# Attention loop: the P-low subtract divided evenly between Pool and Vector, and the next pair's QK and max chunks re-timed and interleaved with the score and PV matmuls

A Trainium2 kernel in raw Bass, reviewed for correctness before it was run.

## The reference

~~~python
import numpy as np
import jax
import jax.numpy as jnp
def _softmax(x, axis=-1):
    return jax.nn.softmax(x, axis=axis)
def _gelu(x):
    return jax.nn.gelu(x, approximate=True)
def _silu(x):
    return jax.nn.silu(x)
def _sigmoid(x):
    return jax.nn.sigmoid(x)
def _layernorm(x, axis=-1, eps=1e-05):
    m = jnp.mean(x, axis=axis, keepdims=True)
    v = jnp.var(x, axis=axis, keepdims=True)
    return (x - m) / jnp.sqrt(v + eps)
def _scatter_add(tgt, idx, src, axis=0):
    return tgt.at[idx].add(src)
def _segment_sum(src, seg, n):
    return jax.ops.segment_sum(src, seg, n)
kernel_name = 'mk_conv_preact_d2_conv_nchw768_r2_ae757d'
def setup_inputs(seed: int=0):
    np.random.seed(seed)
    _w = jnp.asarray
    def _rec_inputs():
        import jax
        import jax.numpy as jnp
        _gk = jax.random.key(seed)
        x = -0.0001538 + 1 * jax.random.normal(jax.random.fold_in(_gk, 1), (8, 384, 32, 32), jnp.float32)
        return x
    x = _rec_inputs()
    def _L0_conv_setup():
        import jax, jax.numpy as jnp
        import numpy as np
        DIM = 384
        NUM_HEADS = 8
        HEAD_DIM = DIM // NUM_HEADS
        SCALE = HEAD_DIM ** (-0.5)
        key = jax.random.key(seed)
        k1, k2, k3, k4 = jax.random.split(key, 4)
        B, C, H, W = (8, DIM, 32, 32)
        x = jax.random.normal(k1, (B, C, H, W), dtype=jnp.float32)
        w_qkv = jax.random.normal(k2, (3 * DIM, DIM), dtype=jnp.float32) * DIM ** (-0.5)
        w_proj = jax.random.normal(k3, (DIM, DIM), dtype=jnp.float32) * DIM ** (-0.5)
        b_proj = jax.random.normal(k4, (DIM,), dtype=jnp.float32) * 0.02
        return {'x': x, 'w_qkv': w_qkv, 'w_proj': w_proj, 'b_proj': b_proj}
    _L0_conv_all = _L0_conv_setup()
    _L0_conv_in = {k: v for k, v in _L0_conv_all.items() if k in ('w_qkv', 'w_proj', 'b_proj')}
    del _L0_conv_all
    def _L1_conv_setup():
        import jax, jax.numpy as jnp
        import numpy as np
        B, C, H, W = (8, 384, 32, 32)
        CO, KS = (384, 3)
        def _conv(x, w, b):
            y = jax.lax.conv_general_dilated(x, w, (1, 1), [(1, 1), (1, 1)], dimension_numbers=('NCHW', 'OIHW', 'NCHW'))
            return y + b[None, :, None, None]
        def _deform_conv(x, offset, mask, w, b):
            b_, c_, h_, w_ = x.shape
            co, _, kh, kw = w.shape
            K = kh * kw
            off = offset.reshape(b_, K, 2, h_, w_)
            ky = (jnp.arange(K) // kw).astype(x.dtype)
            kx = (jnp.arange(K) % kw).astype(x.dtype)
            py = off[:, :, 0] + (jnp.arange(h_, dtype=x.dtype) - 1.0)[None, None, :, None] + ky[None, :, None, None]
            px = off[:, :, 1] + (jnp.arange(w_, dtype=x.dtype) - 1.0)[None, None, None, :] + kx[None, :, None, None]
            y0 = jnp.floor(py)
            x0 = jnp.floor(px)
            wy1 = py - y0
            wx1 = px - x0
            y0i = y0.astype(jnp.int32)
            x0i = x0.astype(jnp.int32)
            def corner(yi, xi, wt):
                valid = (yi >= 0) & (yi < h_) & (xi >= 0) & (xi < w_)
                yc = jnp.clip(yi, 0, h_ - 1)
                xc = jnp.clip(xi, 0, w_ - 1)
                g = jax.vmap(lambda im, yy, xx: im[:, yy, xx])(x, yc, xc)
                return g * (wt * valid)[:, None]
            p = corner(y0i, x0i, (1.0 - wy1) * (1.0 - wx1) * mask) + corner(y0i, x0i + 1, (1.0 - wy1) * wx1 * mask) + corner(y0i + 1, x0i, wy1 * (1.0 - wx1) * mask) + corner(y0i + 1, x0i + 1, wy1 * wx1 * mask)
            out = jnp.einsum('bckhw,ock->bohw', p, w.reshape(co, c_, K))
            return out + b[None, :, None, None]
        key = jax.random.key(seed)
        ks = jax.random.split(key, 6)
        x = jax.random.normal(ks[0], (B, C, H, W), jnp.float32)
        proj_w = jax.random.normal(ks[1], (CO, C, KS, KS), jnp.float32) * 0.02
        proj_b = jnp.zeros((CO,), jnp.float32)
        off_w = jax.random.normal(ks[2], (2 * KS * KS, C, KS, KS), jnp.float32) * 0.01
        off_b = jax.random.normal(ks[3], (2 * KS * KS,), jnp.float32) * 0.01
        mask_w = jax.random.normal(ks[4], (KS * KS, C, KS, KS), jnp.float32) * 0.01
        mask_b = jax.random.normal(ks[5], (KS * KS,), jnp.float32) * 0.01
        gamma = jnp.ones((CO,), jnp.float32)
        beta = jnp.zeros((CO,), jnp.float32)
        return {'x': x, 'proj_w': proj_w, 'proj_b': proj_b, 'off_w': off_w, 'off_b': off_b, 'mask_w': mask_w, 'mask_b': mask_b, 'gamma': gamma, 'beta': beta}
    _L1_conv_all = _L1_conv_setup()
    _L1_conv_in = {k: v for k, v in _L1_conv_all.items() if k in ('proj_w', 'proj_b', 'off_w', 'off_b', 'mask_w', 'mask_b', 'gamma', 'beta')}
    del _L1_conv_all
    return {'x': x, 'L0_conv_w_qkv': _L0_conv_in['w_qkv'], 'L0_conv_w_proj': _L0_conv_in['w_proj'], 'L0_conv_b_proj': _L0_conv_in['b_proj'], 'L1_conv_proj_w': _L1_conv_in['proj_w'], 'L1_conv_proj_b': _L1_conv_in['proj_b'], 'L1_conv_off_w': _L1_conv_in['off_w'], 'L1_conv_off_b': _L1_conv_in['off_b'], 'L1_conv_mask_w': _L1_conv_in['mask_w'], 'L1_conv_mask_b': _L1_conv_in['mask_b'], 'L1_conv_gamma': _L1_conv_in['gamma'], 'L1_conv_beta': _L1_conv_in['beta']}
def reference(x, L0_conv_w_qkv, L0_conv_w_proj, L0_conv_b_proj, L1_conv_proj_w, L1_conv_proj_b, L1_conv_off_w, L1_conv_off_b, L1_conv_mask_w, L1_conv_mask_b, L1_conv_gamma, L1_conv_beta):
    import jax
    import jax.numpy as jnp
    def _L0_conv_ref(x, w_qkv, w_proj, b_proj):
        import jax, jax.numpy as jnp
        import numpy as np
        DIM = 384
        NUM_HEADS = 8
        HEAD_DIM = DIM // NUM_HEADS
        SCALE = HEAD_DIM ** (-0.5)
        B, C, H, W = x.shape
        N = H * W
        nh, hd = (NUM_HEADS, HEAD_DIM)
        tokens = x.reshape(B, C, N).transpose(0, 2, 1)
        qkv = tokens @ w_qkv.T
        qkv = qkv.reshape(B, N, 3, nh, hd).transpose(2, 0, 3, 1, 4)
        q, k, v = (qkv[0], qkv[1], qkv[2])
        attn = jnp.einsum('bhnd,bhmd->bhnm', q, k) * SCALE
        attn = jax.nn.softmax(attn, axis=-1)
        out = jnp.einsum('bhnm,bhmd->bhnd', attn, v)
        out = out.transpose(0, 2, 1, 3).reshape(B, N, C)
        out = out @ w_proj.T + b_proj
        return out.transpose(0, 2, 1).reshape(B, C, H, W)
    def _L1_conv_ref(x, proj_w, proj_b, off_w, off_b, mask_w, mask_b, gamma, beta):
        import jax, jax.numpy as jnp
        import numpy as np
        B, C, H, W = (8, 384, 32, 32)
        CO, KS = (384, 3)
        def _conv(x, w, b):
            y = jax.lax.conv_general_dilated(x, w, (1, 1), [(1, 1), (1, 1)], dimension_numbers=('NCHW', 'OIHW', 'NCHW'))
            return y + b[None, :, None, None]
        def _deform_conv(x, offset, mask, w, b):
            b_, c_, h_, w_ = x.shape
            co, _, kh, kw = w.shape
            K = kh * kw
            off = offset.reshape(b_, K, 2, h_, w_)
            ky = (jnp.arange(K) // kw).astype(x.dtype)
            kx = (jnp.arange(K) % kw).astype(x.dtype)
            py = off[:, :, 0] + (jnp.arange(h_, dtype=x.dtype) - 1.0)[None, None, :, None] + ky[None, :, None, None]
            px = off[:, :, 1] + (jnp.arange(w_, dtype=x.dtype) - 1.0)[None, None, None, :] + kx[None, :, None, None]
            y0 = jnp.floor(py)
            x0 = jnp.floor(px)
            wy1 = py - y0
            wx1 = px - x0
            y0i = y0.astype(jnp.int32)
            x0i = x0.astype(jnp.int32)
            def corner(yi, xi, wt):
                valid = (yi >= 0) & (yi < h_) & (xi >= 0) & (xi < w_)
                yc = jnp.clip(yi, 0, h_ - 1)
                xc = jnp.clip(xi, 0, w_ - 1)
                g = jax.vmap(lambda im, yy, xx: im[:, yy, xx])(x, yc, xc)
                return g * (wt * valid)[:, None]
            p = corner(y0i, x0i, (1.0 - wy1) * (1.0 - wx1) * mask) + corner(y0i, x0i + 1, (1.0 - wy1) * wx1 * mask) + corner(y0i + 1, x0i, wy1 * (1.0 - wx1) * mask) + corner(y0i + 1, x0i + 1, wy1 * wx1 * mask)
            out = jnp.einsum('bckhw,ock->bohw', p, w.reshape(co, c_, K))
            return out + b[None, :, None, None]
        h, w = (x.shape[-2], x.shape[-1])
        max_off = float(min(h, w) // 4)
        offset = jnp.clip(_conv(x, off_w, off_b), -max_off, max_off)
        mask = 2.0 * jax.nn.sigmoid(_conv(x, mask_w, mask_b))
        y = _deform_conv(x, offset, mask, proj_w, proj_b)
        mean = y.mean(axis=(0, 2, 3))
        var = y.var(axis=(0, 2, 3))
        yn = (y - mean[None, :, None, None]) * jax.lax.rsqrt(var + 1e-05)[None, :, None, None]
        yn = yn * gamma[None, :, None, None] + beta[None, :, None, None]
        return jax.nn.gelu(yn, approximate=False)
    def _gn(v, G=32, eps=1e-05):
        B_, C_, H_, W_ = v.shape
        g = v.reshape(B_, G, C_ // G, H_, W_)
        m = jnp.mean(g, axis=(2, 3, 4), keepdims=True)
        s = jnp.var(g, axis=(2, 3, 4), keepdims=True)
        return ((g - m) / jnp.sqrt(s + eps)).reshape(v.shape)
    def _ln_c(v, eps=1e-06):
        m = jnp.mean(v, axis=1, keepdims=True)
        s = jnp.var(v, axis=1, keepdims=True)
        return (v - m) / jnp.sqrt(s + eps)
    def _ln_t(v, eps=1e-05):
        m = jnp.mean(v, axis=-1, keepdims=True)
        s = jnp.var(v, axis=-1, keepdims=True)
        return (v - m) / jnp.sqrt(s + eps)
    def _to_tokens(v):
        B_, C_, H_, W_ = v.shape
        return v.reshape(B_, C_, H_ * W_).transpose(0, 2, 1)
    def _from_tokens(t, like):
        B_, C_, H_, W_ = like.shape
        return t.transpose(0, 2, 1).reshape(B_, C_, H_, W_)
    x = x + _L0_conv_ref(_gn(x), L0_conv_w_qkv, L0_conv_w_proj, L0_conv_b_proj)
    x = x + _L1_conv_ref(_gn(x), L1_conv_proj_w, L1_conv_proj_b, L1_conv_off_w, L1_conv_off_b, L1_conv_mask_w, L1_conv_mask_b, L1_conv_gamma, L1_conv_beta)
    return x
_drawn_inputs = setup_inputs
def setup_inputs(seed=0):
    import zlib
    import numpy as np
    out = dict(_drawn_inputs(seed))
    spreads = {'L1_conv_proj_b': (0.0, 0.8), 'L1_conv_gamma': (1.0, 0.2), 'L1_conv_beta': (0.0, 0.1)}
    factors = {'L0_conv_b_proj': 2.715, 'L1_conv_off_b': 3.239}
    for name, (base, spread) in spreads.items():
        noise = np.random.default_rng([zlib.crc32(name.encode()), seed]).standard_normal(out[name].shape)
        drawn = base * np.exp(spread * noise) if base else spread * noise
        out[name] = jnp.asarray(drawn.astype(out[name].dtype))
    for name, factor in factors.items():
        out[name] = (out[name] * factor).astype(out[name].dtype)
    return out
~~~

## The kernel before

This version passed the check below.

Parts that the change does not touch are left out, as marked.

~~~python
import concourse.bass as bass
from concourse import mybir
from contextlib import ExitStack
import numpy as np
BATCH, CH, HW, PIX = 8, 384, 32, 1024
PART = 128
CT = CH // PART
HEADS, HD = 8, 48
PAIRS = HEADS // 2
HEAD_B = 64
PAIR_ROWS = HEAD_B + HD
GN_GROUPS = 32
GN_EPS, BN_EPS = 1e-5, 1e-5
TAPS = 9
MAX_OFF = HW // 4
OFF_CH = 3 * TAPS
ROWS = OFF_CH + 1
LO_ROW = 32
HALF = 512
QT = PIX // PART
TILE_ROWS = HW // QT
VCOL = 2 * HD + 1
SCALE = HD ** -0.5
W_SCALE = 256.0
W_UN = 1.0 / W_SCALE
MAX_ROW, MAX_UNIT = HD, 16.0
PAD = HW + 2
MCOLS = (TILE_ROWS + 2 * MAX_OFF) * HW
def tap_segments(j, ky):
    first = max(0, TILE_ROWS * j + 1 - ky - MAX_OFF)
    last = min(HW - 1, TILE_ROWS * j + TILE_ROWS + MAX_OFF - ky)
    lo, hi = first * HW, (last + 1) * HW
    segs = []
    if lo < HALF:
        segs.append((lo, min(hi, HALF)))
    if hi > HALF:
        segs.append((max(lo, HALF), hi))
    return segs
def chunk_schedule():
    pre = [("gn", 0, "D")]
    pre += [(("v", n), 0, "AD") for n in range(QT)]
    def pair_prep(i):
        out = [(("qk", i, w, h), 0, "AD") for w in range(2) for h in range(2)]
        out += [(("max", i, n), 0, "D") for n in range(4 * QT)]
        return out + [(("maxT", i), 0, "A")]
    for i in range(PAIRS):
        pre += pair_prep(i)
    pre += [(("oT", t, h), 0, "AD") for t in range(CT) for h in range(2)]
    pre += [(("proj", t, h), 0, "D") for t in range(CT) for h in range(2)]
    pre += [("gn2", 0, "D")]
    pre += [(("conv", h), 0, "A") for h in range(2)]
    pre += [(("comb", h), 0, "D") for h in range(2)]
    prep = [(("pos", h), "A") for h in range(2)] + [(("mask", h), "D") for h in range(2)] \
        + [(("hx", h), "A") for h in range(2)]
    pre += [(("pre",) + n, 0, r) for n, r in prep]
    tail = [(("next", "hy", 0), 0, "D"), (("next", "z"), 0, "AD")]
    pre += tail
    loop = []
    for ky in range(3):
        nky = (ky + 1) % 3
        for j in range(QT):
            last = j == QT - 1
            hj, hky = (0, nky) if last else (j + 1, ky)
            for n, _ in enumerate(tap_segments(hj, hky)):
                loop.append((("hy", ky, j, n), 0, "D"))
            loop.append((("z", ky, j), 0, "AD"))
            for n, r in PREP_AT.get(j, []):
                loop.append((("prep", ky) + n, 0, r))
    return pre, loop
PREP_AT = {0: [(("pos", 0), "A")], 1: [(("pos", 1), "A")], 2: [(("mask", 0), "D")], 3: [(("mask", 1), "D")],
           4: [(("hx", 0), "A")], 5: [(("hx", 1), "A")]}
PRE, LOOP = chunk_schedule()
if len(PRE) % 2:
    PRE = [("skip", 0, "")] + PRE
if len(LOOP) % 2:
    raise ValueError("loop's chunks must pair up")
INDEX = {n: g for g, (n, _, _) in enumerate(PRE)}
LINDEX = {n: g for g, (n, _, _) in enumerate(LOOP)}
NPRE, NLOOP = len(PRE), len(LOOP)
KX = 3
def reads(table, upto, who):
    return sum(who in r for _, _, r in table[:upto])
PRE_A, PRE_D = reads(PRE, NPRE, "A"), reads(PRE, NPRE, "D")
LOOP_A, LOOP_D = reads(LOOP, NLOOP, "A"), reads(LOOP, NLOOP, "D")
NSKIP = sum(n == "skip" for n, _, _ in PRE)
PER_FULL = NPRE - NSKIP + KX * NLOOP
PER_A, PER_D = PRE_A + KX * LOOP_A, PRE_D + KX * LOOP_D
STEPS = HEADS * QT
TAP_STEPS = TAPS * QT
POOL_STEPS = [s for s in range(STEPS) if s % 4 == 1]
DVE_STEPS = [s for s in range(STEPS) if s % 4 != 1]
NEXT_AT = [[("qk", 0, 0)], [("qk", 0, 1)], [("qk", 1, 0)], [("qk", 1, 1)]] + [[] for _ in range(12)]
_n = 0
for _s, _k in zip(range(4, 14), (4, 4, 3, 3, 3, 3, 3, 3, 3, 3)):
    NEXT_AT[_s] = [("max", _n + q) for q in range(_k)]
    _n += _k
NEXT_AT[15] = [("maxT",)]
def next_chunks(i, s16):
    if i + 1 >= PAIRS:
        return []
    return [(n[0], i + 1) + n[1:] for n in NEXT_AT[s16]]
DVE_LINKS = 60
PRE_SEGS = len(tap_segments(0, 0))
LOOP_SEGS = sum(n[0] == "hy" for n, _, _ in LOOP)
PER_SEGS = PRE_SEGS + KX * LOOP_SEGS
PER_SAMPLED = TAP_STEPS + 1
def build(nc, x, wqk, wv, wp, wd, wc, bias_p, bias_c, bias_d, gamma, beta, c16, c32, out, x1_d, y_d):
    fp32, fp16, bf16 = mybir.dt.float32, mybir.dt.float16, mybir.dt.bfloat16
    ALU, ACT, AX = mybir.AluOpType, mybir.ActivationFunctionType, mybir.AxisListType
    ctx = ExitStack()
    with ctx:
        def sb(name, shape, dt):
            return ctx.enter_context(nc.sbuf_tensor(name, shape, dt))
        def sem(name):
            return ctx.enter_context(nc.semaphore(name))
        X1 = sb("X1", [128, CT, PIX], fp32)
        XN = sb("XN", [128, CT, PIX], fp32)
        XHL = sb("XHL", [128, 2, CT, PIX], fp16)
        XP = sb("XP", [128, 2, CT, PAD, PAD], fp16)
        QS = sb("QS", [128, 2, 2, PIX], fp16)
        KS = sb("KS", [128, 2, 2, PIX], fp16)
        KL = sb("KL", [128, 2, 2, PIX], fp16)
        VS = sb("VS", [128, QT, HEADS, VCOL + 1], fp16)
        P32 = sb("P32", [128, 3, PIX], fp32)
        PL = sb("PL", [128, 3, PIX], fp16)
        TAPW = CT * CH
        WALL = sb("WALL", [128, (2 * TAPS + 2) * TAPW], fp16)
        WQK = sb("WQK", [128, 2, CT, 2 * PAIRS, PAIR_ROWS], fp16)
        WP = sb("WP", [128, 2, CT, CH], fp16)
        WC = sb("WC", [128, CT * TAPS, 2 * OFF_CH], fp16)
        C16 = sb("C16", [128, 29 * 128 + PIX], fp16)
        C32 = sb("C32", [128, 128 + 128 + ROWS + 8], fp32)
        BIAS = sb("BIAS", [128, 4, CT], fp32)
        CBIAS = sb("CBIAS", [128, 1], fp32)
        MXP = sb("MXP", [128, 2 * QT, 2], fp32)
        MX = sb("MX", [128, 2 * QT], fp32)
        MR = sb("MR", [2 * QT, 128], fp16)
        OLO = sb("OLO", [128, 2, 4, HD], fp32)
        OSUM = sb("OSUM", [128, 2, 4, HD], fp32)
        ORS = sb("ORS", [128, 2, 4], fp32)
        ST6 = sb("ST6", [128, 6, 6], fp32)
        MV = sb("MV", [128, 2], fp32)
        GM = sb("GM", [128, 8], fp32)
        BST = sb("BST", [128, CT, 2 * BATCH, 6], fp32)
        BMV = sb("BMV", [128, CT, 2], fp32)
        BSC = sb("BSC", [128, 4, CT], fp32)
        CV = P32[:, 0, :]
        POSM = P32[:, 1, :]
        PTMP = P32[:, 2, :]
        POSS = sb("POSS", [128, PIX], fp16)
        TV = P32
        H16 = PL[:, 0, :]
        HL = sb("HL", [128, 3, PIX], fp16)
        HX = VS[:, :, :, :].rearrange("p a h c -> p (a h c)")[:, 0:6 * PIX].bitcast(fp32).rearrange("p (k n) -> p k n", k=3)
        M32 = sb("M32", [128, 2, MCOLS], fp32)
        MHL = sb("MHL", [128, 2, 2, MCOLS], fp16)
        ZHL = sb("ZHL", [128, 2, 2, CH], fp16)
        WDH, WDL, WVO = 0, TAPS * TAPW, 2 * TAPS * TAPW
        SELP, SELM, SELY, SELX, BASE = 0, 1280, 2560, 3584, 3712
        IDENT, GMAT, CMB, COL = C32[:, 0:128], C32[:, 128:256], C32[:, 256:256 + ROWS], 256 + ROWS
        IS_POS, TWO_MASK, NEG_POS, NEG_LO, MHALF = [C32[:, COL + n:COL + n + 1] for n in range(5)]
        G = [ctx.enter_context(nc.psum_tensor(f"G{n}", [128, HALF], fp32)) for n in range(2)]
        R6 = ctx.enter_context(nc.psum_tensor("R6", [128, 6, HALF], fp32))
        ST = [R6[:, 2 * n:2 * n + 2, :].rearrange("p a n -> p (a n)") for n in range(2)]
        O = [R6[:, 4 + n, 0:4 * VCOL] for n in range(2)]
# ... lines 166 to 190 left out
        p_low_pool = sem("p_low_pool")
        pv_done = sem("pv_done")
        o_low = sem("o_low")
        o_norm = sem("o_norm")
# ... lines 195 to 216 left out
        for t in range(CT):
            n = 2 * PAIRS * 2 * HD
            dst = [[WQK[:, hl, t, :, half * HEAD_B:half * HEAD_B + HD] for hl in range(2)] for half in range(2)]
            pieces.append((wqk[:, t * n:(t + 1) * n], n, dst))
        pieces.append((wv, TAPW, [[WALL[:, WVO + hl * TAPW:WVO + (hl + 1) * TAPW] for hl in range(2)]]))
        pieces.append((wp, TAPW, [[WP[:, hl, :, :].rearrange("p t n -> p (t n)") for hl in range(2)]]))
        pieces.append((wc, CT * TAPS * OFF_CH, [[WC[:, :, hl * OFF_CH:(hl + 1) * OFF_CH] for hl in range(2)]]))
        for n in range(TAPS // 1):
            pieces.append((wd[:, n * TAPW:(n + 1) * TAPW], TAPW,
                           [[WALL[:, o + n * TAPW:o + (n + 1) * TAPW] for o in (WDH, WDL)]]))
        def staged(n, k):
            src, cols, dst = pieces[n]
            s = stage[n % 2][:, 0:cols]
            if len(dst) == 2:
                return s.rearrange("p (m a d) -> p m a d", a=2, d=HD)[:, :, k, :]
            if dst[0][0].shape[1:] != s.shape[1:]:
                return s.rearrange("p (m d) -> p m d", d=OFF_CH)
            return s
        NP = len(pieces)
# ... lines 236 to 241 left out
        ON = XN[:, :, :].rearrange("p t n -> p (t n)").rearrange("p (q c) -> p q c", q=QT)
        def high_view(s):
            return P32[:, s % 3, :].bitcast(bf16).rearrange("p (n two) -> p n two", two=2)[:, :, 1]
        def full_at(name, b):
# ... lines 246 to 252 left out
        def _(sp):
# ... lines 254 to 271 left out
            def batch(b):
                for i in range(PAIRS):
                    sp.wait_ge(act_read, act_at(("maxT", i), b))
                    for hd in range(2):
                        sp.dma_start(QS[MAX_ROW:MAX_ROW + 1, i % 2, hd, :],
# ... lines 277 to 296 left out
        def _(pool):
# ... lines 298 to 303 left out
            with pool.Fori(0, BATCH) as b:
                for g in range(2):
# ... lines 306 to 309 left out
                    if g == 0:
                        pool.memset(VS[:, :, :, 2 * HD:2 * HD + 1], 1.0).then_inc(ones_ready, 1)
                        for t in range(CT):
                            pool.wait_ge(xn_ready, b * 6 + t + 1)
                            pool.tensor_tensor(X1[:, t, :], X1[:, t, :], BIAS[:, 0, t:t + 1].to_broadcast([128, PIX]),
                                               ALU.add).then_inc(x_biased, 1)
                        for s in POOL_STEPS:
                            pool.wait_ge(p_exp, b * STEPS + s + 1)
                            pool.tensor_tensor(PL[:, s % 3, :], P32[:, s % 3, :], high_view(s),
                                               ALU.subtract).then_inc(p_low_pool, 1)
                    else:
# ... lines 321 to 335 left out
        def _(act):
# ... lines 337 to 343 left out
            with act.Fori(0, BATCH) as b:
# ... lines 345 to 347 left out
                def norm(g):
# ... lines 349 to 352 left out
                    if g == 1:
                        for t in range(CT):
                            act.wait_ge(xn_ready, b * 6 + 3 + t + 1)
                            act.activation(XP[:, 0, t, 1:HW + 1, 1:HW + 1],
                                           XN[:, t, :].rearrange("p (h w) -> p h w", w=HW),
                                           ACT.Copy).then_inc(xph_ready, 1)
                def extra(name):
                    if name[0] == "qk":
                        _, i, w, h = name
                        ps = chunk(name)
                        cols = slice(h * HALF, (h + 1) * HALF)
                        dst = (QS, KS)[w]
                        for hd in range(2):
                            r = hd * HEAD_B
                            for o in ((r,), (r, HEAD_B - r))[w]:
                                last = act.activation(dst[o:o + HD, i % 2, hd, cols], ps[r:r + HD, :],
                                                      ACT.Copy, scale=W_UN)
                        last.then_inc(act_read, 1)
                    if name[0] == "maxT":
                        ps = chunk(name)
                        if name[1] > 0:
# ... lines 374 to 377 left out
                for n in range(QT):
                    ps = chunk(("v", n))
                    act.activation(VS[:, n, :, HD:2 * HD], ps[:, 0:CH].rearrange("p (h d) -> p h d", d=HD),
                                   ACT.Copy, scale=W_UN).then_inc(act_read, 1)
                for name in [("qk", 0, w, h) for w in range(2) for h in range(2)] + [("maxT", 0)]:
                    extra(name)
                for s in range(STEPS + 2):
                    i, s16 = divmod(s, 2 * QT)
                    if s < STEPS:
                        act.wait_ge(scores_full, b * STEPS + s + 1)
                        if s >= 3:
                            act.wait_ge(pv_done, b * STEPS + s - 2)
                        act.activation(P32[:, s % 3, :], ST[s % 2], ACT.Exp, scale=SCALE).then_inc(p_exp, 1)
                        for name in next_chunks(i, s16):
                            extra(name)
                    if s >= 2 and (s - 2) % QT == QT - 1:
                        act.wait_ge(pv_done, b * STEPS + s - 1)
                        for k in range(2):
                            act.activation(OLO[:, k, :, :], O[k].rearrange("p (q d) -> p q d", d=VCOL)[:, :, 0:HD],
                                           ACT.Copy).then_inc(o_low, 1)
                for t in range(CT):
# ... lines 399 to 479 left out
        def _(dve):
# ... lines 481 to 487 left out
            with dve.Fori(0, BATCH) as b:
# ... lines 489 to 496 left out
                def norm(g):
# ... lines 498 to 504 left out
                                             ALU.mult, ALU.add).then_inc(gn_stats, 1)
                    name = ("gn", "gn2")[g]
                    dve.tensor_copy(GM[:, 0:2], chunk(name)[:, 0:2]).then_inc(dve_read, 1)
                    dve.wait_ge(dve_read, dve_at(name, b))
                    link(dve.scalar_tensor_tensor(GM[:, 2:3], GM[:, 0:1], GM[:, 0:1], GM[:, 1:2],
                                                  ALU.mult, ALU.subtract))
                    dve.tensor_scalar(GM[:, 3:4], GM[:, 2:3], -1.0, GN_EPS, ALU.mult, ALU.add).then_inc(gn_var, 1)
                    dve.wait_ge(gn_rstd, b * 2 + g + 1)
                    dve.scalar_tensor_tensor(GM[:, 5:6], GM[:, 0:1], -1.0, GM[:, 4:5],
                                             ALU.mult, ALU.mult).then_inc(gn_shift, 1)
                    for t in range(CT):
                        dve.wait_ge(xn_ready, b * 6 + 3 * g + t + 1)
                        link(dve.tensor_copy(XHL[:, 0, t, :], XN[:, t, :]))
                        dve.tensor_tensor(XHL[:, 1, t, :], XN[:, t, :], XHL[:, 0, t, :],
                                          ALU.subtract).then_inc(x_split, 1)
                def extra(name):
                    ps = chunk(name) if name[0] != "maxT" else None
                    if name[0] == "qk":
                        _, i, w, h = name
                        cols = slice(h * HALF, (h + 1) * HALF)
                        dve.wait_ge(act_read, act_at(name, b))
                        for hd in range(2):
                            r = hd * HEAD_B
                            o = (HEAD_B - r, r)[w]
                            high, low = (QS, KS)[w], (QS, KL)[w]
                            last = dve.scalar_tensor_tensor(low[o:o + HD, i % 2, hd, cols], ps[r:r + HD, :], W_UN,
                                                            high[r:r + HD, i % 2, hd, cols], ALU.mult, ALU.subtract)
                        last.then_inc(dve_read, 1)
                    if name[0] == "max":
                        n = name[2]
                        dve.reduce_max(MXP[:, n // 2, n % 2:n % 2 + 1], ps[:, :], AX.X).then_inc(dve_read, 1)
                        if n == 4 * QT - 1:
                            dve.wait_ge(dve_read, dve_at(name, b))
                            dve.reduce_max(MX[:, :], MXP[:, :, :], AX.X).then_inc(max_ready, 1)
                dve.wait_ge(x_in, b * 16 + 16)
                norm(0)
                for n in range(QT):
                    ps = chunk(("v", n))
                    dve.wait_ge(act_read, act_at(("v", n), b))
                    dve.scalar_tensor_tensor(VS[:, n, :, 0:HD], ps[:, 0:CH].rearrange("p (h d) -> p h d", d=HD), W_UN,
                                             VS[:, n, :, HD:2 * HD], ALU.mult, ALU.subtract).then_inc(dve_read, 1)
                for name, _, _ in PRE[INDEX[("qk", 0, 0, 0)]:INDEX[("maxT", 0)]]:
                    extra(name)
                for s in range(STEPS + 2):
                    i, s16 = divmod(s, 2 * QT)
                    if s in DVE_STEPS:
                        dve.wait_ge(p_exp, b * STEPS + s + 1)
                        dve.tensor_tensor(PL[:, s % 3, :], P32[:, s % 3, :], high_view(s),
                                          ALU.subtract).then_inc(p_low_dve, 1)
                    if s < STEPS:
                        for name in next_chunks(i, s16):
                            extra(name)
                    if s >= 2 and (s - 2) % QT == QT - 1:
                        head = (s - 2) // QT
                        for k in range(2):
                            ov = O[k].rearrange("p (q d) -> p q d", d=VCOL)
                            dve.wait_ge(o_low, b * 2 * HEADS + 2 * head + k + 1)
                            dve.reciprocal(ORS[:, k, :], ov[:, :, 2 * HD])
                            link(dve.tensor_tensor(OSUM[:, k, :, :], ov[:, :, HD:2 * HD], OLO[:, k, :, :], ALU.add))
                            dve.tensor_tensor(ON[:, 4 * k:4 * k + 4, head * HD:(head + 1) * HD], OSUM[:, k, :, :],
                                              ORS[:, k, :].unsqueeze(2).to_broadcast([128, 4, HD]),
                                              ALU.mult).then_inc(o_norm, 1)
                for t in range(CT):
                    for h in range(2):
                        ps = chunk(("oT", t, h))
                        dve.wait_ge(act_read, act_at(("oT", t, h), b))
                        dve.tensor_tensor(XHL[:, 1, t, h * HALF:(h + 1) * HALF], ps[:, :],
                                          XHL[:, 0, t, h * HALF:(h + 1) * HALF], ALU.subtract).then_inc(dve_read, 1)
                dve.wait_ge(x_biased, b * 3 + 3)
                for t in range(CT):
                    for h in range(2):
                        cols = slice(h * HALF, (h + 1) * HALF)
                        dve.scalar_tensor_tensor(X1[:, t, cols], chunk(("proj", t, h))[:, :], W_UN, X1[:, t, cols],
                                                 ALU.mult, ALU.add).then_inc(dve_read, 1)
                dve.wait_ge(dve_read, dve_at(("proj", CT - 1, 1), b))
                norm(1)
                for h in range(2):
                    cols = slice(h * HALF, (h + 1) * HALF)
                    dve.tensor_scalar(POSM[0:ROWS, cols], chunk(("comb", h))[0:ROWS, :], CBIAS[0:ROWS, :], -80.0,
                                      ALU.add, ALU.max).then_inc(dve_read, 1)
                for h in range(2):
                    cols = slice(h * HALF, (h + 1) * HALF)
                    dve.wait_ge(dve_read, dve_at(("comb", h), b))
                    link(dve.tensor_scalar(CV[0:ROWS, cols], POSM[0:ROWS, cols], -float(MAX_OFF), float(MAX_OFF),
                                           ALU.max, ALU.min))
                    link(dve.scalar_tensor_tensor(CV[0:ROWS, cols], CV[0:ROWS, cols], IS_POS[0:ROWS, :],
                                                  C16[0:ROWS, BASE + h * HALF:BASE + (h + 1) * HALF], ALU.mult, ALU.add))
                    dve.wait_ge(z_exp, b * 2 + h + 1)
                    link(dve.tensor_scalar_add(PTMP[0:ROWS, cols], PTMP[0:ROWS, cols], 1.0))
                    link(dve.reciprocal(PTMP[0:ROWS, cols], PTMP[0:ROWS, cols]))
                    link(dve.scalar_tensor_tensor(POSM[0:ROWS, cols], PTMP[0:ROWS, cols], TWO_MASK[0:ROWS, :],
                                                  CV[0:ROWS, cols], ALU.mult, ALU.add))
                    link(dve.tensor_copy(POSS[0:ROWS, cols], POSM[0:ROWS, cols]))
                    dve.tensor_tensor(POSS[LO_ROW:LO_ROW + ROWS, cols], POSM[0:ROWS, cols], POSS[0:ROWS, cols],
                                      ALU.subtract).then_inc(pos_ready, 1)
                def hat_halves(ps, h, buf, read_count, hat_count, wait_link):
                    cols = slice(h * HALF, (h + 1) * HALF)
# ... lines 602 to 700 left out
        def _(pe):
# ... lines 702 to 704 left out
            with pe.Fori(0, BATCH) as b:
# ... lines 706 to 708 left out
                        who = PRE[g - 2][2]
                        if "A" in who:
                            pe.wait_ge(act_read, b * PER_A + reads(PRE, g - 1, "A"))
                        if "D" in who:
                            pe.wait_ge(dve_read, b * PER_D + reads(PRE, g - 1, "D"))
                    return G[g % 2]
                def products(out, operands):
                    for n, (l, r) in enumerate(operands):
                        last = pe.matmul(out, l, r, start=(n == 0), stop=(n == len(operands) - 1))
                    return last
                def norm(g):
                    pe.wait_ge(gn_stats, b * 2 + g + 1)
                    out = bank(("gn", "gn2")[g])
                    pe.matmul(out[:, 0:2], GMAT, MV[:, :], start=True, stop=True).then_inc(chunk_full, 1)
                def extra(name):
                    if name[0] == "qk":
                        _, i, w, h = name
                        cols = slice(h * HALF, (h + 1) * HALF)
                        out = bank(name)
                        products(out[0:PAIR_ROWS, :],
                                 [(WQK[:, wp_, t, 2 * i + w, :], XHL[:, xp_, t, cols])
                                  for t in range(CT) for wp_, xp_ in ((0, 0), (0, 1), (1, 0))]).then_inc(chunk_full, 1)
                    if name[0] == "max":
                        _, i, n = name
                        hd, q, h = n // (2 * QT), n // 2 % QT, n % 2
                        if n == 0:
                            pe.wait_ge(dve_read, dve_at(("qk", i, 1, 1), b))
                        out = bank(name)
                        pe.matmul(out[:, :], QS[0:PAIR_ROWS, i % 2, hd, q * 128:(q + 1) * 128],
                                  KS[0:PAIR_ROWS, i % 2, hd, h * HALF:(h + 1) * HALF],
                                  start=True, stop=True).then_inc(chunk_full, 1)
                    if name[0] == "maxT":
                        pe.wait_ge(max_ready, b * PAIRS + name[1] + 1)
                        out = bank(name)
                        pe.transpose(out[0:2 * QT, 0:128], MX[:, :], IDENT).then_inc(chunk_full, 1)
                norm(0)
                for n in range(QT):
                    if n == 0:
                        pe.wait_ge(x_split, b * 6 + 3)
                    out = bank(("v", n))
                    wv_ = [WALL[:, WVO + a * TAPW:WVO + (a + 1) * TAPW].rearrange("p (t c) -> p t c", t=CT) for a in range(2)]
                    products(out[:, 0:CH], [(XHL[:, xp_, t, n * 128:(n + 1) * 128], wv_[wp_][:, t, :])
                                            for t in range(CT) for xp_, wp_ in ((0, 0), (0, 1), (1, 0))]).then_inc(chunk_full, 1)
                for name, _, _ in PRE[INDEX[("qk", 0, 0, 0)]:INDEX[("maxT", 0)] + 1]:
                    extra(name)
                def pv(s):
                    head, kt = divmod(s, QT)
                    if s in POOL_STEPS:
                        pe.wait_ge(p_low_pool, b * len(POOL_STEPS) + POOL_STEPS.index(s) + 1)
                    else:
                        pe.wait_ge(p_low_dve, b * len(DVE_STEPS) + DVE_STEPS.index(s) + 1)
                    if s == 0:
                        pe.wait_ge(ones_ready, b + 1)
                    if kt == 0 and head > 0:
                        pe.wait_ge(o_norm, b * 2 * HEADS + 2 * head)
                    for q in range(QT):
                        ov = O[q // 4].rearrange("p (q d) -> p q d", d=VCOL)[:, q % 4, :]
                        pe.matmul(ov, high_view(s)[:, q * 128:(q + 1) * 128], VS[:, kt, head, 0:VCOL],
                                  start=(kt == 0 and q % 4 == 0), stop=False, skip_group_check=True)
                        last = pe.matmul(ov[:, HD:VCOL], PL[:, s % 3, q * 128:(q + 1) * 128],
                                         VS[:, kt, head, HD:VCOL], start=False, stop=(kt == QT - 1),
                                         skip_group_check=True)
                    last.then_inc(pv_done, 1)
                for s in range(STEPS + 2):
                    i, s16 = divmod(s, 2 * QT)
                    if s < STEPS:
                        hd, kt = divmod(s16, QT)
                        if s16 == 0:
                            pe.wait_ge(maxrow_in, b * 32 * PAIRS + 32 * (i + 1))
                        if s >= 2:
                            pe.wait_ge(p_exp, b * STEPS + s - 1)
                        for h in range(2):
                            cols = slice(h * HALF, (h + 1) * HALF)
                            out = ST[s % 2][:, cols]
                            pe.matmul(out, KS[0:PAIR_ROWS, i % 2, hd, kt * 128:(kt + 1) * 128],
                                      QS[0:PAIR_ROWS, i % 2, hd, cols], start=True, stop=False)
                            last = pe.matmul(out, KL[0:PAIR_ROWS, i % 2, hd, kt * 128:(kt + 1) * 128],
                                             QS[0:PAIR_ROWS, i % 2, hd, cols], start=False, stop=True)
                        last.then_inc(scores_full, 1)
                        for name in next_chunks(i, s16):
                            extra(name)
                    if s >= 2:
                        pv(s - 2)
                pe.wait_ge(o_norm, b * 2 * HEADS + 2 * HEADS)
                for t in range(CT):
                    for h in range(2):
                        out = bank(("oT", t, h))
                        for q in range(4):
                            last = pe.transpose(out[:, q * 128:(q + 1) * 128], ON[:, 4 * h + q, t * 128:(t + 1) * 128], IDENT)
                        last.then_inc(chunk_full, 1)
                pe.wait_ge(dve_read, dve_at(("oT", CT - 1, 1), b))
                for t in range(CT):
                    for h in range(2):
                        out = bank(("proj", t, h))
                        products(out[:, :], [(WP[:, wp_, k, t * 128:(t + 1) * 128], XHL[:, xp_, k, h * HALF:(h + 1) * HALF])
                                             for k in range(CT) for wp_, xp_ in ((0, 0), (0, 1), (1, 0))]).then_inc(chunk_full, 1)
                norm(1)
                pe.wait_ge(xph_ready, b * 3 + 3)
                pe.wait_ge(xpl_ready, b * 3 + 3)
                for h in range(2):
                    out = bank(("conv", h))
                    terms = [(t, kx * 3 + ky, a) for a in range(2) for t in range(CT) for kx in range(3) for ky in range(3)]
                    half = len(terms) // 2
                    for n in range(half):
                        for c in range(2):
                            t, tap, a = terms[c * half + n]
                            kx, ky = divmod(tap, 3)
                            row = h * (HW // 2) + ky
                            r = c * HEAD_B
                            last = pe.matmul(out[r:r + 2 * OFF_CH, :], WC[:, t * TAPS + tap, :],
                                             XP[:, a, t, row:row + HW // 2, kx:kx + HW],
                                             start=(n == 0), stop=(n == half - 1))
                    last.then_inc(chunk_full, 1)
                for h in range(2):
                    pe.wait_ge(act_read, act_at(("conv", h), b))
                    out = bank(("comb", h))
                    pe.matmul(out[0:ROWS, :], CMB, CV[:, h * HALF:(h + 1) * HALF],
                              start=True, stop=True).then_inc(chunk_full, 1)
                zero = C16[:, SELP + TAPS * 128:SELP + (TAPS + 1) * 128]
                for k in range(6):
                    last = pe.matmul(R6[:, k, :], zero, C16[:, 0:HALF], start=True, stop=False, skip_group_check=True)
                last.then_inc(sampled, 1)
                for kind, sel in (("pos", SELP), ("mask", SELM)):
                    for h in range(2):
                        if kind == "pos":
                            pe.wait_ge(pos_ready, b * 2 + h + 1)
                        out = bank(("pre", kind, h))
                        pe.matmul(out[:, :], C16[:, sel:sel + 128], POSS[:, h * HALF:(h + 1) * HALF],
                                  start=True, stop=True).then_inc(chunk_full, 1)
                hats_b = 2 * (TAPS + 1)
                for h in range(2):
                    pe.wait_ge(hl_ready, b * hats_b + h + 1)
                    out = bank(("pre", "hx", h))
                    pe.matmul(out[:, :], C16[:, SELX:SELX + 128], HL[:, 0, h * HALF:(h + 1) * HALF],
                              start=True, stop=True).then_inc(chunk_full, 1)
                for n, (lo, hi) in enumerate(tap_segments(0, 0)):
                    out = bank(("next", "hy", n))
                    pe.matmul(out[:, 0:hi - lo], C16[:, SELY:SELY + 128], HL[:, 0, lo:hi],
                              start=True, stop=True).then_inc(chunk_full, 1)
                def z_products(out, j, high, low):
                    products(out[:, 0:CH],
# ... lines 850 to 853 left out
                with pe.Fori(0, KX) as kx:
# ... lines 855 to 868 left out
                    for ky in range(3):
                        nky = (ky + 1) % 3
                        wd_at = {}
                        for j in range(QT):
# ... lines 873 to 879 left out
                            for n, (lo, hi) in enumerate(segs):
                                out = loop_bank(("hy", ky, j, n))
                                pe.matmul(out[:, 0:hi - lo], C16[:, SELY + nj * 128:SELY + (nj + 1) * 128],
                                          HL[:, hky, lo:hi], start=True, stop=True).then_inc(chunk_full, 1)
                            def sample(t):
                                for zp_, mp_ in ((0, 0), (0, 1), (1, 0)):
                                    for lo, hi in now:
                                        o = lo - now[0][0]
                                        bk = 2 * t + lo // HALF
                                        last = pe.matmul(R6[:, bk, lo % HALF:lo % HALF + hi - lo],
                                                         ZHL[:, buf, zp_, t * 128:(t + 1) * 128],
                                                         MHL[:, buf, mp_, o:o + hi - lo],
                                                         start=False, stop=False, skip_group_check=True)
                                return last
                            pe.wait_ge(m_low, base_seg + made)
# ... lines 895 to 903 left out
                            for (kind, h), _ in PREP_AT.get(j, []):
# ... lines 905 to 911 left out
                                out = loop_bank(("prep", ky, kind, h))
                                pe.matmul(out[:, :], lhs, rhs, start=True, stop=True).then_inc(chunk_full, 1)
                            sample(2).then_inc(sampled, 1)
                            made += len(segs)
# ... lines 916 to 952 left out
def kernel(x, L0_conv_w_qkv, L0_conv_w_proj, L0_conv_b_proj, L1_conv_proj_w, L1_conv_proj_b, L1_conv_off_w,
# ... lines 954 to 956 left out
    x = np.asarray(x)
    qkv = np.asarray(L0_conv_w_qkv).reshape(3, PAIRS, 2, HD, PART, CT)
    per_channel = lambda a: np.asarray(a).reshape(PART, CT)
    off = np.asarray(L1_conv_off_w).reshape(3, 3, 2, CH, 3, 3).transpose(2, 1, 0, 3, 4, 5).reshape(2 * TAPS, CH, 3, 3)
# ... lines 961 to 980 left out
    arrays = {k: np.ascontiguousarray(v) for k, v in arrays.items()}
    nc = bacc.Bacc("TRN2", target_bir_lowering=False, num_devices=1)
    args = [nc.dram_tensor(k, v.shape, mybir.dt.from_np(v.dtype), kind="ExternalInput").ap() for k, v in arrays.items()]
    shape = [BATCH, PART, CT * PIX]
    out = nc.dram_tensor("out", shape, mybir.dt.float32, kind="ExternalOutput").ap()
    x1_d = nc.dram_tensor("x1_scratch", shape, mybir.dt.float32, kind="Internal").ap()
    y_d = nc.dram_tensor("y_scratch", shape, mybir.dt.float32, kind="Internal").ap()
# ... lines 988 to 991 left out
~~~

## The change

The change rebalances the software pipeline of the attention loop. Pool takes every odd low-part subtract and Vector every even one. The next pair's projections are packed into two steps, its 32 max chunks are spread over twelve, and the max transpose comes one step earlier. On the tensor engine the chunks go between the two score halves and between quarters of the PV product, so that waits for a chunk bank hide behind other matmuls. Vector drains the chunks before its subtract, so that the two chunk banks free up sooner.

~~~diff
--- before.py
+++ after.py
@@ -86,16 +86,16 @@
 PER_FULL = NPRE - NSKIP + KX * NLOOP
 PER_A, PER_D = PRE_A + KX * LOOP_A, PRE_D + KX * LOOP_D
 STEPS = HEADS * QT
 TAP_STEPS = TAPS * QT
-POOL_STEPS = [s for s in range(STEPS) if s % 4 == 1]
-DVE_STEPS = [s for s in range(STEPS) if s % 4 != 1]
-NEXT_AT = [[("qk", 0, 0)], [("qk", 0, 1)], [("qk", 1, 0)], [("qk", 1, 1)]] + [[] for _ in range(12)]
-_n = 0
-for _s, _k in zip(range(4, 14), (4, 4, 3, 3, 3, 3, 3, 3, 3, 3)):
-    NEXT_AT[_s] = [("max", _n + q) for q in range(_k)]
-    _n += _k
-NEXT_AT[15] = [("maxT",)]
+POOL_STEPS = [s for s in range(STEPS) if s % 2 == 1]
+DVE_STEPS = [s for s in range(STEPS) if s % 2 == 0]
+NEXT_AT = [[] for _ in range(2 * QT)]
+for _n in range(4):
+    NEXT_AT[_n // 2].append(("qk", _n // 2, _n % 2))
+for _n in range(4 * QT):
+    NEXT_AT[2 + _n * 12 // (4 * QT)].append(("max", _n))
+NEXT_AT[14] = [("maxT",)]
 def next_chunks(i, s16):
     if i + 1 >= PAIRS:
         return []
     return [(n[0], i + 1) + n[1:] for n in NEXT_AT[s16]]
@@ -546,15 +546,15 @@
                 for name, _, _ in PRE[INDEX[("qk", 0, 0, 0)]:INDEX[("maxT", 0)]]:
                     extra(name)
                 for s in range(STEPS + 2):
                     i, s16 = divmod(s, 2 * QT)
+                    if s < STEPS:
+                        for name in next_chunks(i, s16):
+                            extra(name)
                     if s in DVE_STEPS:
                         dve.wait_ge(p_exp, b * STEPS + s + 1)
                         dve.tensor_tensor(PL[:, s % 3, :], P32[:, s % 3, :], high_view(s),
                                           ALU.subtract).then_inc(p_low_dve, 1)
-                    if s < STEPS:
-                        for name in next_chunks(i, s16):
-                            extra(name)
                     if s >= 2 and (s - 2) % QT == QT - 1:
                         head = (s - 2) // QT
                         for k in range(2):
                             ov = O[k].rearrange("p (q d) -> p q d", d=VCOL)
@@ -750,46 +750,57 @@
                     products(out[:, 0:CH], [(XHL[:, xp_, t, n * 128:(n + 1) * 128], wv_[wp_][:, t, :])
                                             for t in range(CT) for xp_, wp_ in ((0, 0), (0, 1), (1, 0))]).then_inc(chunk_full, 1)
                 for name, _, _ in PRE[INDEX[("qk", 0, 0, 0)]:INDEX[("maxT", 0)] + 1]:
                     extra(name)
-                def pv(s):
+                def pv(s, first, count):
                     head, kt = divmod(s, QT)
+                    if first == 0:
+                        pv_waits(s, head, kt)
+                    for q in range(first, first + count):
+                        ov = O[q // 4].rearrange("p (q d) -> p q d", d=VCOL)[:, q % 4, :]
+                        pe.matmul(ov, high_view(s)[:, q * 128:(q + 1) * 128], VS[:, kt, head, 0:VCOL],
+                                  start=(kt == 0 and q % 4 == 0), stop=False, skip_group_check=True)
+                        last = pe.matmul(ov[:, HD:VCOL], PL[:, s % 3, q * 128:(q + 1) * 128],
+                                         VS[:, kt, head, HD:VCOL], start=False, stop=(kt == QT - 1),
+                                         skip_group_check=True)
+                    if first + count == QT:
+                        last.then_inc(pv_done, 1)
+                def pv_waits(s, head, kt):
                     if s in POOL_STEPS:
                         pe.wait_ge(p_low_pool, b * len(POOL_STEPS) + POOL_STEPS.index(s) + 1)
                     else:
                         pe.wait_ge(p_low_dve, b * len(DVE_STEPS) + DVE_STEPS.index(s) + 1)
                     if s == 0:
                         pe.wait_ge(ones_ready, b + 1)
                     if kt == 0 and head > 0:
                         pe.wait_ge(o_norm, b * 2 * HEADS + 2 * head)
-                    for q in range(QT):
-                        ov = O[q // 4].rearrange("p (q d) -> p q d", d=VCOL)[:, q % 4, :]
-                        pe.matmul(ov, high_view(s)[:, q * 128:(q + 1) * 128], VS[:, kt, head, 0:VCOL],
-                                  start=(kt == 0 and q % 4 == 0), stop=False, skip_group_check=True)
-                        last = pe.matmul(ov[:, HD:VCOL], PL[:, s % 3, q * 128:(q + 1) * 128],
-                                         VS[:, kt, head, HD:VCOL], start=False, stop=(kt == QT - 1),
-                                         skip_group_check=True)
-                    last.then_inc(pv_done, 1)
                 for s in range(STEPS + 2):
                     i, s16 = divmod(s, 2 * QT)
+                    chunks = []
                     if s < STEPS:
                         hd, kt = divmod(s16, QT)
+                        chunks = next_chunks(i, s16)
                         if s16 == 0:
                             pe.wait_ge(maxrow_in, b * 32 * PAIRS + 32 * (i + 1))
                         if s >= 2:
                             pe.wait_ge(p_exp, b * STEPS + s - 1)
                         for h in range(2):
+                            if h == 1 and chunks and chunks[0][0] == "max":
+                                extra(chunks.pop(0))
                             cols = slice(h * HALF, (h + 1) * HALF)
                             out = ST[s % 2][:, cols]
                             pe.matmul(out, KS[0:PAIR_ROWS, i % 2, hd, kt * 128:(kt + 1) * 128],
                                       QS[0:PAIR_ROWS, i % 2, hd, cols], start=True, stop=False)
                             last = pe.matmul(out, KL[0:PAIR_ROWS, i % 2, hd, kt * 128:(kt + 1) * 128],
                                              QS[0:PAIR_ROWS, i % 2, hd, cols], start=False, stop=True)
                         last.then_inc(scores_full, 1)
-                        for name in next_chunks(i, s16):
-                            extra(name)
-                    if s >= 2:
-                        pv(s - 2)
+                    for k in range(4):
+                        if k % 2 == 0 and chunks:
+                            extra(chunks.pop(0))
+                        if s >= 2:
+                            pv(s - 2, 2 * k, 2)
+                    for name in chunks:
+                        extra(name)
                 pe.wait_ge(o_norm, b * 2 * HEADS + 2 * HEADS)
                 for t in range(CT):
                     for h in range(2):
                         out = bank(("oT", t, h))
~~~

## The check

The check is the build for the chip, then a run in the instruction-level simulator with its race detector on. The run must end, and the outputs must be finite and agree with the reference within bounds. The ways it can end:

A. it passes
B. a data race: two accesses to the same memory (SBUF, PSUM or DRAM) that nothing orders, a PSUM bank conflict among them
C. a semaphore race: a wait that different increments can meet, or an increment or clear that is not ordered with a wait and can change what the wait sees
D. deadlock or hang: instructions wait on each other for ever, whether the build finds the cycle, the simulator stops, or the run times out
E. NaN or inf turns up in an output or on the way
F. wrong values: finite, but they differ from the reference by more than the check allows
G. a read of memory that was never written or still holds another tile's data, or an access out of bounds
H. the build refuses the kernel: no space, an operand or instruction that the hardware rules do not allow, or a check of the builder such as low-precision accumulation
I. the chip stops the program with an error

## The review, before the run

**Chunk order and counts.** `NEXT_AT` now gives two qk chunks at step 0 of a pair and two at step 1. Max chunks follow as 3,3,2 repeated over steps 2–13, because `2 + 31 * 12 // 32` is 13, and maxT comes at step 14. This is still PRE's order, so `INDEX`, the bank parity and the `act_at`/`dve_at` counts hold. `next_chunks` builds a new list, so `chunks.pop(0)` does not alter the table. PE pops at most three chunks inside a step, and the trailing `for name in chunks` catches any rest.

**Deadlock (the least trusted place).** PE can now block inside a step.
- The first max of step s, between the score halves, needs chunk g-2, which belongs to step s-1. Vector reads it before its step s-1 subtract. Vector got there through exp(s-2) and any step s-2 normalisation, and both need only PE work already issued.
- The third chunk, at `k == 2`, needs the first chunk of the same step read. Vector must have finished step s-1, at worst waiting for exp(s-1). That exp needs scores(s-1) and pv(s-4), both earlier on PE.
- At step 2, `max` 0 waits for Vector's read of `qk` 1,1. ACT's reads at step 1 come after exp and before its O copies, so nothing waits on PE's second half.
- At steps 0 and 1, ACT waits for the second qk, which PE issues after half of pv(s-2). There kt is 6 or 7, so `o_norm` is not involved. p_low(s-2) comes from Vector's even step s-2 or from Pool.
- pv with kt=0, at s=8h+2, needs the normalisation of Vector step 8h+1. That needs pv(8h-1), which PE issued in step 8h+1.
- maxT at step 14 needs `max_ready` from Vector step 13. Its row DMA is awaited at the next pair's step 0.

**P32 and PL, three slots each.** `act.wait_ge(pv_done, b * STEPS + s - 2)` holds exp(s) until pv(s-3) is done. pv(s-3) itself waited for the matching p_low. Both writers of PL wait for `p_exp`, so a slot changing hands between Pool and Vector is ordered. Step 63 moves from Vector to Pool. pv(63) waits for `p_low_pool`, ACT's final copies wait for pv_done, and Vector waits for `o_low`, so later uses of P32 as `CV` or `POSM` stay ordered.

**Semaphores.** Pool and Vector each do 32 subtracts per batch and increment separate semaphores. The waits use `len(...)` and `index(...)` of the new lists, so the last value is b*32+32 on each. `pv_done` still rises once per step, on the quarter where `first + count == QT`. `pv_waits` runs before the first quarter and covers the others, since PE is in order.

**QS, KS, KL.** Pair i+1 overwrites the buffer of pair i-1. Its qk matmuls follow the first scores of pair i on PE, and only max chunks may enter between score halves. ACT and Vector write after chunk_full, hence after the last reader. The earlier maxT sends its row into the other pair's buffer, not the one being scored. MXP and MX are reused only after chunk_full of chunks that PE issued behind the previous maxT.

**PSUM.** Scores use R6 banks 0–3, O uses banks 4–5, and chunks use G. The first score group is closed by `stop=True` before a max enters. O keeps its q order, with `start` only at kt=0 and q%4==0. The Trainium skill's PSUM page says such a start clears the bits of the whole bank. Matmuls into G do not touch those bits, so the sums are unchanged.

**Python scope and numerics.** `extra` and `pv` have their own locals. `cols` and `out` are set after the popped chunk, and `pv_waits` is defined before the first call. Pool already ran this same fp32-minus-bf16 subtract into fp16, so values should match. Shapes and allocations do not change.

**Residual doubt.** Parts left out could assume the old split of steps, though every visible use is derived from the lists.

A 0.91, B 0.03, C 0.01, D 0.03, E 0.003, F 0.01, G 0.003, H 0.003, I 0.001

Forecast: A

## The result

The version passed the check.

## Which parts matter

Each of these was run through the same check:

- the change without its part at lines 90 to 97 (from `POOL_STEPS = [s for s in range(STEPS) if s % 4 == 1]`) of the kernel before: passed the check

## Why

The change moves work in time. The `p_low` waits are still counted from the lists that it edits, the chunk waits from `PRE`, whose order it keeps, and no wait needs something that sits behind it. The walk below is by reading; only the two runs are evidence of execution.

**PE waits between the score halves.** In code order, PE issues score half 0, then at most one max chunk (`if h == 1 and chunks and chunks[0][0] == "max":`), then half 1, then `scores_full`. That max needs its G bank free, which means chunk g-2, with the new lists always one from the previous step. In steps 2–13 the groups are 3,3,2 repeated. Vector reaches that read on work PE has already issued.

The third chunk of a step is popped at `k == 2`, after `scores_full`. It needs the first chunk of the same step to have been read, and nothing on that path waits for the rest of PE's step.

A slip here would hang the loop: popping all three maxes before half 1 while Vector still subtracted before draining. At pair step 2, PE would hold half 1 behind Vector's read of the first max. Vector would stand at the earlier `dve.wait_ge(p_exp, b * STEPS + s + 1)`. ACT's exp waits for `scores_full`, which comes after half 1. Not run.

**P32 and PL.** There are three slots, and each now alternates between Pool and Vector. `act.wait_ge(pv_done, b * STEPS + s - 2)` holds exp(s) until pv(s-3) has finished reading its slot. Both subtracts wait for that exp, so the PL slot is free too.

That count assumes one `pv_done` per step, which `if first + count == QT:` keeps. Incrementing on every quarter would let ACT copy O while pv(s-2) still runs. P32 would still be held, since exp(s) also waits for `scores_full`, which PE issues after pv(s-3). Not run.

**Split semaphores.** The waits `b * len(POOL_STEPS) + POOL_STEPS.index(s) + 1` and its Vector twin follow the lists: 32 increments each per batch. `pv_waits` runs only before the first quarter, but PE is in order, so it covers the others, `o_norm` included.

**Accumulation in O.** `start=(kt == 0 and q % 4 == 0)` still fires once per bank and head, at q=0 and q=4. By the Trainium skill's PSUM page, a start clears the written bits of the whole bank in the quadrants it writes. Tying start to the first q of each quarter would clear them again at q=2 and q=6. The kt=0 sums of the earlier columns would then be overwritten at kt=1. Not run. Chunks go to G, so they leave those bits alone.

**QS, KS, KL.** The qk chunks of pair i+1 are issued after the first scores of pair i. Their writers wait for the chunk, so the last reader of pair i-1 has finished.

**What the runs settle.** The full version passed. So did the version with the old step lists, the new PE interleaving and the new Vector order. The new schedule is therefore not what makes the interleaving safe.

That second run also reaches `for name in chunks:`. The old lists put four max chunks in two steps, and only three are popped earlier. With the new lists, that trailing loop never has anything left.

Not settled: the new lists alone, the Vector reorder alone, and whether that reorder is needed. By reading, one max between the halves is safe with either Vector order. Guards in lines left out, such as those around reuse of `MR`, were not checked.

## On a chip

The pass shows a run without a reported race; it says nothing of speed on silicon. The Trainium skill's SBUF page says a Vector instruction with two SBUF inputs contends with a GpSimd instruction that reads SBUF. Whether the even split gains time is therefore open, and no chip run is shown.

## The review in hindsight

The forecast was right. The deciding step was to ask, for each point where PE can now block, which chunk it waits for and what Vector must do first: "The first max of step s, between the score halves, needs chunk g-2, which belongs to step s-1." That uses the real 3,3,2 grouping and closes the new wait that stands before `scores_full`; the review treats the one between PV quarters separately.

One link is short. For the third chunk the review says Vector finished step s-1 "at worst waiting for exp(s-1)". When s-1 is 8h+1 with h > 0, Vector also normalises a head in that step. Pair step 2 is such a case and has three chunks. It still holds. The normalisation needs `o_low`, and so the pv(s-3) that PE issued in step s-1. PE has also already waited for `o_norm` in the kt=0 quarter before `k == 2`.

The review says the trailing loop "catches any rest" without noting that the new lists leave none, so only the run with the old lists reaches it.

It did not take up the reuse of `MR`, whose guards are in lines left out.

## What to carry to other kernels

When chunks are moved between matmuls of an in-order engine, list for each new blocking point which earlier chunk must be drained, and check that the drainer's path needs nothing issued behind that point. When one product is cut into parts, check that its completion still increments once, that its waits precede the first part, and that the start still fires once per PSUM bank for each accumulation. Derive the wait counts from the same lists that split the work; here both the old and the new lists passed with the same PE code.
